# A change to a kernel

A Trainium2 kernel in raw Bass. Each change is traced through the code before it is run; then its result is given, and at the end why.

## The inputs

From the reference program:

~~~python
kernel_name = 'mk_gnn_ffn_d2_gnn_r16_4bb171'
~~~

The reference program's inputs, by name, type and shape:

~~~text
x: float32 [6250, 256]
src: int32 [100000]
dst: int32 [100000]
edge_attr_4: float32 [100000, 4]
edge_weight: float32 [100000]
L0_gnn_W1: float32 [256, 512]
L0_gnn_b1: float32 [512]
L0_gnn_W2: float32 [512, 256]
L0_gnn_b2: float32 [256]
L0_ffn_router_w: float32 [8, 256]
L0_ffn_w1: float32 [8, 256, 256]
L0_ffn_b1: float32 [8, 256]
L0_ffn_w2: float32 [8, 256, 256]
L0_ffn_b2: float32 [8, 256]
L1_gnn_mlp_w: float32 [5, 512, 256]
L1_gnn_mlp_b: float32 [5, 256]
L1_gnn_ew1: float32 [5, 1, 128]
L1_gnn_ew2: float32 [5, 3, 128]
L1_gnn_bn_g: float32 [5, 256]
L1_gnn_bn_b: float32 [5, 256]
L1_ffn_W_gat: float32 [256, 16]
L1_ffn_att_src: float32 [4, 4]
L1_ffn_att_dst: float32 [4, 4]
L1_ffn_b_gat: float32 [16]
L1_ffn_ln_gamma: float32 [16]
L1_ffn_ln_beta: float32 [16]
L1_ffn_W1: float32 [4, 256, 512]
L1_ffn_b1: float32 [4, 512]
L1_ffn_W2: float32 [4, 512, 256]
L1_ffn_b2: float32 [4, 256]
L1_ffn_edge_index: int32 [2, 65536]
~~~

## The kernel

This version passes the check below. Parts that the changes do not touch are left out, as marked.

~~~python
from contextlib import ExitStack
import concourse.bass as bass
from concourse import mybir
F32 = mybir.dt.float32
I32 = mybir.dt.int32
BF16 = mybir.dt.bfloat16
ALU = mybir.AluOpType
ACT = mybir.ActivationFunctionType
AX = mybir.AxisListType
ds = bass.ds
P = 128
N, D = 6250, 256
NT = -(-N // P)
NP = NT * P
FB = D // P
# ... lines 16 to 22 left out
GT = 7
# ... lines 24 to 30 left out
V = 8
LAYERS = 5
HEADS, XD = 4, 4
HX = HEADS * XD
XB = 8
# ... lines 36 to 39 left out
TW = D + 4
AW = HEADS + HX
TRI = 3 * HEADS
GAW = AW + TRI // 2
PAD_D = 24
# ... lines 45 to 48 left out
NC2 = chunks_of(E2)
# ... lines 50 to 53 left out
RA, RC, RD = 3, 6, 2
NQ = -(-E1T // SU) * SU
# ... lines 56 to 58 left out
    def __init__(self, eng, sem, base=0):
        self.eng, self.sem, self.n = eng, sem, base
    def __call__(self, ins, wait=True):
# ... lines 62 to 69 left out
class Space:
    def __init__(self, nc, ctx, sems, name):
        self.nc, self.ctx, self.sems, self.name = nc, ctx, sems, name
    def sb(self, name, shape, dt=F32):
        return self.ctx.enter_context(self.nc.sbuf_tensor(f"{self.name}_{name}", shape, dt))[:]
    def ps(self, name, shape):
        return self.ctx.enter_context(self.nc.psum_tensor(f"{self.name}_{name}", shape, F32))[:]
    def sem(self, name, dma=False, pool_dma=False):
        handle = self.nc.alloc_semaphore(f"{self.name}_{name}")
        if not pool_dma:
            self.sems.append(handle)
        if not (dma or pool_dma):
            self.nc.sync.sem_inc(handle, START)
        return handle
class Sort:
    def __init__(self, sp, sh, T, nchunks, key, rec, row, cw, one, cuts=()):
        parts, self.one = P, one
        self.sh, self.parts, self.T, self.nchunks = sh, parts, T, nchunks
        self.cuts = [0, *cuts, T]
        self.key, self.rec, self.row, self.cw = key, rec, row, cw
        self.win, self.pos = sp.sb("win", [parts, T]), sp.sb("pos", [parts, T])
        self.mask = [sp.sb(f"mask{j}", [parts, T]) for j in range(2)]
        self.rank = [sp.sb(f"rank{j}", [parts, T]) for j in range(2)]
        self.tmp_i, self.tmp_j = self.mask[1].bitcast(I32), self.rank[1].bitcast(I32)
        self.count, self.start = sp.sb("count", [parts, NT]), sp.sb("start", [P, NT])
        self.endcol, self.ends = sp.sb("endcol", [NT, 1]), sp.sb("ends", [P, NT + 1])
        self.len_i, self.len_j = sp.sb("len_i", [P, NT], I32), sp.sb("len_j", [P, NT], I32)
        self.len_f = sp.sb("len_f", [P, NT])
        self.after = sp.sb("after", [NT, nchunks])
        self.sums = sp.ps("sums", [P, 512])
        self.earlier, self.all = self.sums[:, 0:NT], self.sums[:, 64:64 + NT]
        self.endps = self.sums[0:NT, 128:129]
        self.cwps_all = sp.ps("cwps", [P, 1024])
        self.cwps = self.cwps_all[0:1, :]
        self.counted, self.ends_done = sp.sem("counted"), sp.sem("ends_done")
        self.link, self.summed, self.turned = sp.sem("link"), sp.sem("summed"), sp.sem("turned")
        self.after_done, self.winsum, self.rows_done = sp.sem("after_done"), sp.sem("winsum"), sp.sem("rows_done")
        self.part_done = sp.sem("part_done")
    def dve(self, nc, dve):
        sh, parts = self.sh, self.parts
# ... lines 110 to 116 left out
        before = link.n
# ... lines 118 to 142 left out
        sh = self.sh
# ... lines 144 to 152 left out
    def _place(self, nc, dve, link, t0, t1, more):
        sh, parts, n_t, before = self.sh, self.parts, t1 - t0, link.n
# ... lines 155 to 194 left out
    def pe(self, nc, pe):
        sh, parts = self.sh, self.parts
# ... lines 197 to 201 left out
        sh = self.sh
# ... lines 203 to 210 left out
class PackedSort(Sort):
    def __init__(self, sp, sh, T, key, rec, row, one, rows):
        tables = rows[PAIR_ROW:PAIR_ROW + 1, :].bitcast(I32)
        super().__init__(sp, sh, T, NQ, key, rec, row, tables[:, 0:NC1], one)
        self.slots, self.landed = tables[:, PAIR_SLOT:PAIR_SLOT + NC1], tables[:, PAIR_LAND:PAIR_LAND + NC1 // U]
        self.freed, self.work = tables[:, PAIR_FREE:PAIR_FREE + NQ // U], tables[:, PAIR_WORK:PAIR_WORK + NC1]
        self.pair_q, self.pair_w = rows[:, PAIR_Q:PAIR_Q + NC1], rows[:, PAIR_W:PAIR_W + NC1]
        self.wide = self.cwps_all
        self.marks, self.cum, self.low = sp.sb("marks", [P, 3, NT]), sp.sb("cum", [P, NT]), sp.sb("low", [P, NT])
        self.cols, self.split = sp.sb("cols", [NT, 3]), sp.sb("split", [NT, P])
        self.ended = sp.sb("ended", [NT, NC1])
        self.begun = self.after[:, 0:NQ // U]
        self.marked = sp.sem("marked")
    def _lengths(self, nc, link):
        link(nc.vector.tensor_copy(self.len_f, self.all))
    def _tables(self, nc, dve, link):
        sh, ends, row = self.sh, self.ends[:, 1:NT + 1], slice(PAIR_ROW, PAIR_ROW + 1)
        last, cut, begin = (self.marks[:, n, :] for n in range(3))
# ... lines 229 to 266 left out
        sh = self.sh
# ... lines 268 to 272 left out
        for n, by in enumerate((sh.ones[0:NT, :], self.split)):
# ... lines 274 to 281 left out
class Scatter:
    def __init__(self, sp, T, row, rec, table, last_lanes=P):
        self.T, self.row, self.rec, self.table, self.last_lanes = T, row, rec, table, last_lanes
        self.written = [sp.sem(f"written{h}", pool_dma=True) for h in range(RINGS)]
# ... lines 286 to 308 left out
class Gather:
    def __init__(self, sp, nchunks, edges, words, table, width, tracked=True, place=True):
        self.edges, self.words, self.table, self.width = edges, words, table, width
        self.turns = nchunks // SU
        self.rows = [sp.sb(f"rows{s}", [P, U, width]) for s in range(S)] if place else None
        self.here = [sp.sem(f"here{s}", pool_dma=True) for s in range(S)]
        self.used = sp.sem("used") if tracked else None
# ... lines 316 to 323 left out
class Aggregate:
    def __init__(self, sp, sh, g, edges, cw, agg, agge=None, place=True, by=None):
        self.by = by
        self.sh, self.g, self.edges, self.cw, self.agg, self.agge = sh, g, edges, cw, agg, agge
        self.hot = [sp.sb(f"hot{s}", [P, U, P]) for s in range(S)] if place else None
        self.turns = g.turns
        self.hot_ready = sp.sem("hot_ready")
        self.bank = [sp.ps(f"bank{u}", [P, 512]) for u in range(U)]
        self.added = [sp.sem(f"added{u}") for u in range(U)]
        if agge is not None:
            self.edge_added = sp.sem("edge_added")
# ... lines 335 to 379 left out
class FromList(Gather):
    def __init__(self, sp, nchunks, nodes, words, table, width, place):
        super().__init__(sp, nchunks, nodes, words, table, width, place=place)
        self.free = [sp.sem(f"free{s}") for s in range(S)]
# ... lines 384 to 391 left out
class PairAggregate(Aggregate):
    HALVES = 2
    def __init__(self, sp, sh, g, sort_tables, agg, agge, place, weight, listed, by, flat):
        rows = sort_tables[PAIR_ROW:PAIR_ROW + 1, :].bitcast(I32)
        super().__init__(sp, sh, g, None, rows[:, 0:NC1], agg, agge, place=False, by=by)
        self.turns, self.flat, self.listed = NC1 // SU, flat, listed
        self.slots, self.land = rows[:, PAIR_SLOT:PAIR_SLOT + NC1], rows[:, PAIR_LAND:PAIR_LAND + NC1 // U]
        self.free = rows[:, PAIR_FREE:PAIR_FREE + NQ // U]
        self.place, self.weight = place, weight
        self.near = [sp.sb(f"near{h}", [P, U, TW]) for h in range(self.HALVES)]
        self.attr = [sp.sb(f"attr{h}", [P, U, 4]) for h in range(self.HALVES)]
        self.raw = sp.sb("raw", [P, SU, RC])
        self.raw_here = [sp.sem(f"raw_here{s}", dma=True) for s in range(S)]
        self.landed, self.copied, self.attr_made = sp.sem("landed"), sp.sem("copied"), sp.sem("attr_made")
# ... lines 406 to 486 left out
class Ffn:
    def __init__(self, sp, sh, tok, E, HB, w1, b1, w2, b2, func, share, base, out):
        self.sh, self.tok, self.E, self.HB, self.func, self.share = sh, tok, E, HB, func, share
        self.base, self.out = base, out
        self.d = (w1, b1, w2, b2)
        self.w1, self.b1 = sp.sb("w1", [P, E, FB, HB * P]), sp.sb("b1", [P, E * HB])
        self.w2, self.b2 = sp.sb("w2", [P, E * HB, D]), sp.sb("b2", [P, E, D])
        self.nh = min(2, E)
        self.hid = [sp.sb(f"hid{j}", [P, HB, GW]) for j in range(self.nh)]
        self.acc = sp.sb("acc", [P, GT, D])
        self.pre = [sp.ps(f"pre{j}", [P, 2, 512]) for j in range(2)]
        self.y = [sp.ps(f"y{j}", [P, 512]) for j in range(4)]
        self.loaded = [sp.sem(f"loaded{e}", dma=True) for e in range(E)]
        self.pre_done = sp.sem("pre_done")
        self.act_done = [sp.sem(f"act_done{j}") for j in range(2)]
        self.y_done = sp.sem("y_done")
        self.y_used = [sp.sem(f"y_used{j}") for j in range(4)]
        self.base_here, self.link, self.stored = sp.sem("base_here", dma=True), sp.sem("link"), sp.sem("stored")
    def sp_load(self, nc, sp):
        w1, b1, w2, b2 = self.d
        sp.dma_start(self.b1, b1.rearrange("e (b p) -> p (e b)", p=P),
                     allow_slow_non_contiguous=True).then_inc(self.loaded[0], 16)
        sp.dma_start(self.b2, b2.partition_broadcast(P)).then_inc(self.loaded[0], 16)
        for e in range(self.E):
            sp.dma_start(self.w1[:, e], w1[e].rearrange("(f p) h -> p f h", p=P)).then_inc(self.loaded[e], 16)
            sp.dma_start(self.w2[:, e * self.HB:(e + 1) * self.HB],
                         w2[e].rearrange("(b p) d -> p b d", p=P)).then_inc(self.loaded[e], 16)
    FIRST, OTHER = 4 * 16, 2 * 16
    def sp(self, nc, sp):
# ... lines 516 to 529 left out
        sp.dma_start(self.out[at:at + whole * P, :].rearrange("(t p) d -> p t d", p=P),
                     self.acc[:, 0:whole, :]).then_inc(self.stored, 16)
        if rest:
            sp.dma_start(self.out[at + whole * P:at + rows, :], self.acc[0:rest, whole, :]).then_inc(self.stored, 16)
        sp.wait_ge(self.stored, START + NG * 16 + (16 if rest else 0))
    def pe(self, nc, pe):
        E, HB = self.E, self.HB
        def up(g, e):
            pe.wait_ge(self.loaded[e], self.OTHER if e else self.FIRST)
            for b in range(HB):
                j = b % 2
                pe.wait_ge(self.act_done[j], START + (g * E + e) * (HB // 2) + b // 2)
# ... lines 542 to 547 left out
        def down(g, e):
            for j in range(2):
                pe.wait_ge(self.act_done[j], START + (g * E + e + 1) * (HB // 2))
# ... lines 551 to 558 left out
        nc.tensor.sem_inc(self.y_done, self.nh * GT)
# ... lines 560 to 565 left out
    def act(self, nc, act):
        E, HB, nh = self.E, self.HB, self.nh
        act.wait_ge(self.loaded[0], self.FIRST)
        hold(act)
        for g in range(0, NG):
            for e in range(E):
                act.wait_ge(self.y_done, START + (g * E + e + 1) * GT)
                for b in range(HB):
                    act.wait_ge(self.pre_done, START + (g * E + e) * HB + b + 1)
                    nc.scalar.activation(self.hid[e % nh][:, b, :].rearrange("p (m n) -> p m n", m=2),
                                         self.pre[b % 2][:, :, 0:HW], self.func,
                                         bias=self.b1[:, e * HB + b:e * HB + b + 1]).then_inc(self.act_done[b % 2], 1)
    def dve(self, nc, dve):
        E = self.E
        dve.wait_ge(self.loaded[0], self.FIRST)
        hold(dve)
        for g in range(0, NG):
            dve.wait_ge(self.base_here, (g + 1) * 16)
            for e in range(E):
                for s in range(GT):
                    j = s % 4
                    n = len(range(j, GT, 4))
                    share = self.share[:, ds(g * GT + s, 1), e]
                    a = self.acc[:, s, :]
                    dve.wait_ge(self.y_used[j], START + (g * E + e) * n + s // 4)
                    nc.vector.scalar_tensor_tensor(a, self.b2[:, e, :], share, a, ALU.mult,
                                                   ALU.add).then_inc(self.link, 1)
                    dve.wait_ge(self.link, START + (g * E + e) * GT + s + 1)
                    dve.wait_ge(self.y_done, START + (g * E + e + self.nh) * GT + s + 1)
# ... lines 595 to 620 stand in the diff
        def load(g):
            j = g % 2
            if g > 1:
                sp.wait_ge(self.stored[j], g // 2 * 16)
            sp.dma_start(self.acc[j], group_rows(self.base, g)).then_inc(self.here[j], 16)
            for old, (table, _) in zip(self.old, self.parts):
                sp.dma_start(old[j], group_rows(table, g)).then_inc(self.here[j], 16)
        load(0)
        load(1)
        for g in range(NG - 1):
            sp.wait_ge(self.y_used, START + (g + 1) * GT)
            sp.dma_start(group_rows(self.out, g), self.acc[g % 2]).then_inc(self.stored[g % 2], 16)
            if g + 2 < NG:
                load(g + 2)
        j, at = (NG - 1) % 2, (NG - 1) * GW
        sp.wait_ge(self.y_used, START + NG * GT)
        sp.dma_start(self.out[at:at + whole * P, :].rearrange("(t p) d -> p t d", p=P),
                     self.acc[j][:, 0:whole, :]).then_inc(self.stored[j], 16)
        if rest:
            sp.dma_start(self.out[at + whole * P:at + rows, :],
                         self.acc[j][0:rest, whole, :]).then_inc(self.stored[j], 16)
        for k in range(2):
            sp.wait_ge(self.stored[k], (len(range(k, NG, 2)) + (1 if rest and k == j else 0)) * 16)
    def pe(self, nc, pe):
        HB = self.HB
        def up(g):
            for b in range(HB):
# ... lines 648 to 650 left out
                for m in range(2):
                    for f in range(FB):
                        ins = nc.tensor.matmul(self.pre[n % 2][:, m, 0:HW], self.w1[:, f, b * P:(b + 1) * P],
                                               self.tok[:, f, g * GW + m * HW:g * GW + (m + 1) * HW], start=(f == 0),
                                               stop=(f == FB - 1))
                ins.then_inc(self.pre_done, 1)
        def down(g):
            pe.wait_ge(self.act_done, START + (g + 1) * HB)
            for s in range(GT):
                n = g * GT + s
                if n > 3:
# ... lines 662 to 677 stand in the diff
            for b in range(self.HB):
                n = g * self.HB + b
                act.wait_ge(self.pre_done, START + n + 1)
                nc.scalar.activation(self.hid[g % 2][:, b, :].rearrange("p (m n) -> p m n", m=2),
                                     self.pre[n % 2][:, :, 0:HW], ACT.Gelu,
# ... lines 683 to 689 stand in the diff
            for n in range(terms):
                for s in range(GT):
                    a, t = acc[:, s, :], g * GT + s
                    if n:
                        dve.wait_ge(self.part_added, START + (g * terms + n - 1) * GT + s + 1)
                    if n + 1 < terms:
                        of, weight = self.old[n][g % 2][:, s, :], self.parts[n][1][:, t, :]
                    else:
                        of, weight = self.b2, self.share[:, t, :]
# ... lines 699 to 705 left out
class Norm:
    def __init__(self, sp, sh, src, normed=None, both=None, tok=None, head=None, head_out=None, add=None,
                 summed=None, depth=2):
        self.sh, self.src, self.normed, self.both, self.tok = sh, src, normed, both, tok
# ... lines 710 to 716 left out
        self.here = [sp.sem(f"here{j}", dma=True) for j in range(depth)]
        self.link, self.stored = sp.sem("link"), sp.sem("stored")
# ... lines 719 to 739 left out
    def sp(self, nc, sp):
        def load(g, j):
            sp.dma_start(self.x[j % self.depth], group_rows(self.src, g)).then_inc(self.here[j % self.depth], 16)
        def load_next(g, j):
            done = g + (2 - self.depth)
            sp.wait_ge(self.stored, START + done * (16 * self.stores))
# ... lines 746 to 864 left out
class Degree:
    COLS = 16
    def __init__(self, sp, sh, win, place, out, wincol, iota):
        self.sh, self.win, self.place, self.out = sh, win, place, out
        self.wincol, self.iota = wincol, iota
        self.pairs = E1T // (2 * self.COLS)
        self.rest = E1T - self.pairs * 2 * self.COLS
        bf = mybir.dt.bfloat16
        self.in_win = [sp.sb(f"in_win{j}", [P, self.COLS, NT], bf) for j in range(2)]
        self.in_place = [sp.sb(f"in_place{j}", [P, self.COLS, P], bf) for j in range(2)]
        self.low, self.dinv = sp.sb("low", [NT, P]), sp.sb("dinv", [NT, P])
        bank = sp.ps("bank", [P, 512])
        self.deg, self.col = bank[0:NT, 0:P], bank[:, P:P + NT]
        self.made, self.link = sp.sem("made"), sp.sem("link")
        self.counted = sp.sem("counted")
        self.some_done, self.root_done = sp.sem("some_done"), sp.sem("root_done")
        self.dinv_done, self.turned = sp.sem("dinv_done"), sp.sem("turned")
        self.stored = sp.sem("stored", dma=True)
    def _hots(self, nc, t, j, n):
        for to, numbers, of in ((self.in_win[j], self.wincol, self.win), (self.in_place[j], self.iota, self.place)):
# ... lines 885 to 890 left out
        sh, n = self.sh, self.COLS
# ... lines 892 to 934 left out
class Layers:
# ... lines 936 to 940 left out
    def __init__(self, sp, sh, scat, edges, pairs, table, mlp_w, mlp_b, ew1, ew2, bn_g, bn_b):
        self.sh, self.scat, self.d, self.table = sh, scat, (mlp_w, mlp_b, ew1, ew2, bn_g, bn_b), table
# ... lines 943 to 962 left out
        self.loaded, self.ew_clear = sp.sem("loaded", dma=True), sp.sem("ew_clear")
# ... lines 964 to 966 left out
        self.stored = [sp.sem(f"stored{n}") for n in range(3)]
# ... lines 968 to 972 left out
    def sp(self, nc, sp):
        mlp_w, mlp_b, ew1, ew2, bn_g, bn_b = self.d
        def weights(l):
            sp.dma_start(self.w, mlp_w[l].rearrange("(k p) d -> p k d", p=P)).then_inc(self.w_here, 16)
        weights(0)
        for to, src in ((self.b, mlp_b), (self.bn_g, bn_g), (self.bn_b, bn_b)):
            sp.dma_start(to, src.rearrange("l (f p) -> p (l f)", p=P),
                         allow_slow_non_contiguous=True).then_inc(self.loaded, 16)
        sp.wait_ge(self.ew_clear, START + 1)
        hold(sp)
        sp.dma_start(self.ewt[:, :, 0, 3], ew1.rearrange("l k p -> p (l k)"),
                     allow_slow_non_contiguous=True).then_inc(self.loaded, 16)
        for l in range(LAYERS):
            sp.dma_start(self.ewt[:, l, 1, 0:3], ew2[l].rearrange("k p -> p k"),
                         allow_slow_non_contiguous=True).then_inc(self.loaded, 16)
        for l in range(LAYERS):
            words = D if l else TW
# ... lines 990 to 1002 left out
        sh = self.sh
# ... lines 1004 to 1050 left out
        sh = self.sh
# ... lines 1052 to 1109 left out
    def dve(self, nc, dve):
        sh = self.sh
# ... lines 1112 to 1155 left out
        for l in range(LAYERS):
            node_rows(l)
            dve.wait_ge(self.cleared, START + (l + 1) * self.TILES)
            for n in range(3):
                dve.wait_ge(self.stored[n], START + (l + 1) * (self.STORED[n] * 16))
# ... lines 1161 to 1191 left out
class Shares:
    def __init__(self, sp, v, E, all_first, share):
        self.v, self.E, self.all_first, self.share = v, E, all_first, share
        self.rank, self.cmp, self.ex = (sp.sb(n, [P, NT, E]) for n in ("rank", "cmp", "ex"))
        self.most, self.total = sp.sb("most", [P, NT]), sp.sb("total", [P, NT])
        self.low_done, self.ex_done = sp.sem("gate_low"), sp.sem("gate_ex")
    def dve(self, nc, dve, link):
        E = self.E
# ... lines 1200 to 1216 left out
class Tail:
    EARLY, ALL = 2, 3
    HB = 4
    SETS = NC2 // U
    PER = SETS // NG
    UP, DOWN = 2 * HB, GT
    UNIT = UP + DOWN
    STEPS = NC2 // (V * NG)
    NEAR = [0, 2, 4, 6, None, 9, 10, 12, 13, 14]
# ... lines 1226 to 1233 stand in the diff
        flat = sh.agg.rearrange("p f n -> p (f n)")
        self.all = flat[:, 0:NC2 * AW].rearrange("p (c w) -> p c w", w=AW)
# ... lines 1236 to 1242 stand in the diff
        self.top, self.low = sp.sb("top", [P, NT, HEADS]), sp.sb("low", [P, NT, HEADS])
        self.sums = sp.sb("sums", [P, NT, AW])
# ... lines 1245 to 1251 left out
        spent = self.w1[self.EARLY - 1].rearrange("p f h -> p (f h)").bitcast(BF16)
        self.hot = [spent[:, h * V * P:(h + 1) * V * P].rearrange("p (u n) -> p u n", u=V) for h in range(2)]
# ... lines 1254 to 1257 left out
        self.b2q = early.bitcast(BF16)[:, 0:self.ALL * 3 * D].rearrange("p (e q d) -> p e q d", e=self.ALL, q=3)
        self.b2r = flat[0:3, NC2 * AW:NC2 * AW + self.ALL * D].rearrange("p (e d) -> p e d", e=self.ALL)
        self.b2s = sp.sb("b2s", [3, self.ALL, D], BF16)
# ... lines 1261 to 1263 left out
        self.pay, self.pay_rest = [sp.sb(f"pay{h}", [P, V, AW]) for h in range(2)], sp.sb("pay_rest", [P, V, AW])
        self.pay3 = [sp.sb(f"pay3_{h}", [P, 3, V, AW], BF16) for h in range(2)]
        self.node3 = sp.sb("node3", [P, NT, 3, 2 * HEADS], BF16)
        self.bank = [sp.ps(f"bank{h}", [P, 512]) for h in range(2)]
        self.tr = sp.ps("tr", [P, 512])
        self.pre = [sp.ps(f"pre{h}", [P, 512]) for h in range(2)]
# ... lines 1270 to 1276 stand in the diff
        (self.link, self.rows_ready, self.kept, self.cold_ready, self.maxed, self.hot2, self.turn_done,
         self.turn_kept, self.nodes_done, self.z_done, self.ex_done, self.split, self.pay_done, self.paid,
# ... lines 1279 to 1287 left out
        self.gate = Shares(sp, sp.sb("scores", [P, NT, XD]), XD, False, share)
    def pieces(self, j):
        total = self.EARLY * self.UNIT
        return [divmod(n, self.UNIT) for n in range(j * total // self.PER, (j + 1) * total // self.PER)]
# ... lines 1292 to 1299 stand in the diff
        for g in range(0, NG):
            for e in range(self.EARLY):
                sp.wait_ge(self.y_kept, START + (self.unit(g, e) + 1) * GT)
                hold(sp)
                sp.dma_start(group_rows(self.ys[e], g), self.keep).then_inc(self.y_stored, 16)
        for g in range(0, NG):
            sp.wait_ge(self.y_kept, START + (self.unit(g, self.EARLY) + 1) * GT)
            hold(sp)
            sp.dma_start(group_rows(self.ys[self.EARLY], g), self.keep).then_inc(self.y_stored, 16)
        sp.wait_ge(self.y_stored, START + NG * self.ALL * 16)
    def pool(self, nc, pool):
        nc.gpsimd.memset(self.sel_f, 1.0).then_inc(self.consts, 1)
        nc.gpsimd.iota(self.of_head_i, [[-1, HEADS]], base=0, channel_multiplier=1).then_inc(self.made, 1)
# ... lines 1313 to 1318 left out
        pool.wait_ge(self.stored, 16)
        hold(pool)
        for i in range(0, self.SETS // S):
            for s in range(S):
# ... lines 1323 to 1326 left out
                for u in range(U):
                    nc.gpsimd.indirect_dma_start(
                        out=self.rows[s][:, u, :], out_offset=None, in_=self.table,
                        in_offset=bass.IndirectOffsetOnAxis(
                            ap=self.edges[:, (i * S + s) * U + u, 0:1].bitcast(I32), axis=0)).then_inc(self.here[s], 16)
    def landed(self, eng, g, j):
        eng.wait_ge(self.here[j % S], (g * (self.PER // S) + j // S + 1) * (16 * U))
    def act(self, nc, act):
        sh = self.sh
# ... lines 1336 to 1343 left out
        def lift(g, j):
# ... lines 1345 to 1347 left out
            nc.scalar.copy(self.thirds[j % 2], self.rows[s][:, :, AW:GAW].bitcast(BF16)).then_inc(self.lifted, 1)
            nc.scalar.copy(self.all[:, ds(k * U, U), :], self.rows[s][:, :, 0:AW]).then_inc(self.kept, 1)
        def experts(g, pieces):
            for e, n in pieces:
                at = self.unit(g, e)
                if n < self.UP:
# ... lines 1354 to 1357 left out
                    nc.scalar.activation(self.hid[:, b, m * HW:(m + 1) * HW], self.pre[n % 2][:, 0:HW], ACT.Gelu,
                                         bias=self.b1[:, e * self.HB + b:e * self.HB + b + 1]).then_inc(self.gelu_done, 1)
# ... lines 1360 to 1400 left out
    def pe(self, nc, pe):
        sh = self.sh
# ... lines 1403 to 1499 left out
        pe.wait_ge(self.reduced, START + NC2 + 1)
# ... lines 1501 to 1509 left out
        to = self.top[:, ds(w, 1), :]
        nc.vector.tensor_tensor(to, to, red, ALU.max).then_inc(self.maxed, 1)
# ... lines 1512 to 1518 stand in the diff
        link(nc.vector.tensor_copy(self.sel, self.sel_f))
        link(nc.vector.tensor_scalar(self.of_head_i, self.of_head_i, HEADS - 1, None, ALU.bitwise_and))
        link(nc.vector.tensor_scalar(self.of_head, self.of_head_i, 0.0, None, ALU.is_equal))
        for n, to in ((0, self.row[:, :, 0:HEADS]), (1, self.node[:, :, 0:HEADS])):
            link(nc.vector.tensor_tensor(self.prod, self.h16, across(n), ALU.mult))
            link(nc.vector.tensor_reduce(to, by_head(self.prod), AX.X, ALU.add))
        link(nc.vector.tensor_copy(self.row[:, :, HEADS:AW], self.h16))
        source, rest = self.row[:, :, 0:HEADS], self.low
        thirds = self.row[:, :, AW:GAW].bitcast(BF16)
# ... lines 1528 to 1545 left out
        nc.vector.sem_inc(self.reduced, 1)
        nc.vector.sem_inc(self.consts, 1)
# ... lines 1548 to 1575 left out
        dve.wait_ge(self.maxed, START + NC2)
# ... lines 1577 to 1614 left out
        def add(k, h, last=False):
# ... lines 1616 to 1624 left out
        def step(k, h, last, first=False):
            rows = self.all[:, ds(k * V, V), :]
            parts = self.pn[h][:, 0:V * 6 * HEADS].rearrange("p (u q c) -> p u c q", u=V, q=3)
# ... lines 1628 to 1683 left out
class AddTurned:
    def __init__(self, sp, sh, table):
        self.sh, self.table = sh, table
        self.x = [sp.sb(f"x{j}", [P, D]) for j in range(2)]
        self.turn = sp.ps("turn", [P, 512])[:, 0:D]
        self.here = [sp.sem(f"here{j}", dma=True) for j in range(2)]
        self.turned, self.added = sp.sem("turned"), sp.sem("added")
    def sp(self, nc, sp):
        def load(t, j, n):
# ... lines 1693 to 1713 left out
        to = self.sh.agg[:, :, ds(t * P, P)]
        nc.vector.tensor_tensor(to, to, self.turn.rearrange("p (f n) -> p f n", f=FB), ALU.add).then_inc(self.added, 1)
class Spread:
    def __init__(self, sp, sh, take, numbers, pair_q, pair_w, place):
        self.sh, self.numbers, self.pair_q, self.pair_w, self.place = sh, numbers, pair_q, pair_w, place
        self.lane = take(P, 1)
        self.turned = [take(P, P) for j in range(2)]
        self.picks = [take(P, NC1) for j in range(2)]
        self.turn = sp.ps("turn", [P, 2, P])
        self.sums = sp.ps("sums", [P, 1024])
        self.numbered, self.flipped = sp.sem("numbered"), sp.sem("flipped")
        self.made, self.taken = sp.sem("made"), sp.sem("taken")
        self.parts = [(k, min(P, NQ - k)) for k in range(0, NQ, P)]
# ... lines 1727 to 1753 left out
def program(nc, x, src, dst, edge_attr_4, edge_weight, L0_gnn_W1, L0_gnn_b1, L0_gnn_W2, L0_gnn_b2, L0_ffn_router_w,
            L0_ffn_w1, L0_ffn_b1, L0_ffn_w2, L0_ffn_b2, L1_gnn_mlp_w, L1_gnn_mlp_b, L1_gnn_ew1, L1_gnn_ew2,
            L1_gnn_bn_g, L1_gnn_bn_b, L1_ffn_W_gat, L1_ffn_att_src, L1_ffn_att_dst, L1_ffn_b_gat, L1_ffn_ln_gamma,
            L1_ffn_ln_beta, L1_ffn_W1, L1_ffn_b1, L1_ffn_W2, L1_ffn_b2, L1_ffn_edge_index, out, last_phase=99):
    table = lambda name, shape: nc.dram_tensor(name, shape, F32, kind="Internal").ap()
    x0, xn0, x1, both1, x2, x3 = (table(n, [NP, D]) for n in ("x0", "xn0", "x1", "both1", "x2", "x3"))
# ... lines 1760 to 1762 left out
    nodesC, nodesD = table("nodesC", [NP, TW]), table("nodesD", [NP, GAW])
    parts_y = [table(f"part_y{e}", [NP, D]) for e in range(Tail.ALL)]
    lanes = lambda lst: lst.rearrange("(p c) w -> p (c w)", p=P)
    with ExitStack() as whole:
        sb = lambda name, shape, dt=F32: whole.enter_context(nc.sbuf_tensor(name, shape, dt))[:]
        sh = Shared()
        rows = sb("rows", [P, NP])
        cwD = rows[64:65, 0:NC2].bitcast(I32)
        sh.agge = rows[0:4, :]
        sh.h, sh.agg = sb("h", [P, FB, NP]), sb("agg", [P, FB, NP])
        sh.ident, sh.iota, sh.ones = (sb(n, [P, P]) for n in ("ident", "iota", "ones"))
        sh.wincol = sb("wincol", [P, NT])
        sh.scale, sh.shift, sh.dinv_col = sb("scale", [P, FB]), sb("shift", [P, FB]), sb("dinv_col", [P, NT])
        def cut(whole_tile):
            flat, at = whole_tile.rearrange("p f n -> p (f n)"), [0]
            def take(parts, *shape):
                n = 1
                for d in shape:
                    n *= d
                piece = flat[0:parts, at[0]:at[0] + n]
                at[0] += n
                return piece if len(shape) == 1 else piece.rearrange("p (t w) -> p t w", w=shape[1])
            return take
        take = cut(sh.h)
# ... lines 1787 to 1789 left out
        recD, rowD = sb("recD", [P, E2T, RD]), sb("rowD", [P, E2T], I32)
# ... lines 1791 to 1793 left out
        take = cut(sh.agg)
        src_sb, dst_sb = take(P, E1T).bitcast(I32), take(P, E1T).bitcast(I32)
        sh.chunkrow, sh.below = take(P, NC1), take(P, P)
# ... lines 1797 to 1810 left out
        def setup(space):
            sp_ = space("in")
# ... lines 1813 to 1816 left out
            src_here, loaded = sp_.sem("src_here", dma=True), sp_.sem("loaded", dma=True)
            stored, listA_here = sp_.sem("stored", dma=True), sp_.sem("listA_here", dma=True)
            const, padded, recs, ready = (sp_.sem(n) for n in ("const", "padded", "recs", "ready"))
            ended = sp_.sem("ended")
            def load(sp, to, of, done):
# ... lines 1822 to 1948 left out
        def first_sums(space):
            sp_ = space("sums")
            edges = sp_.sb("edges", [P, NC1, RA])
# ... lines 1952 to 1954 left out
            here, zeroed = sp_.sem("here", dma=True), sp_.sem("zeroed")
            with nc.Block() as block:
                @block.sync
                def _(sp):
                    sp.dma_start(edges.rearrange("p c w -> p (c w)"), lanes(listA)).then_inc(here, 16)
# ... lines 1960 to 1968 left out
                def _(dve):
                    nc.vector.memset(sh.agg, 0.0).then_inc(zeroed, 1)
# ... lines 1971 to 1979 left out
                def _(pe):
                    nc.tensor.sem_inc(g.used, AHEAD)
# ... lines 1982 to 1987 left out
                            add.pe(nc, pe, i, j)
                    turn(NT - 1)
# ... lines 1990 to 2000 stand in the diff
                    ffn.act(nc, act)
                @block.tensor
                def _(pe):
                    ffn.pe(nc, pe)
                @block.vector
                def _(dve):
                    if ones is not None:
                        tile, done = ones
                        nc.vector.memset(tile, 1.0).then_inc(done, 1)
                        dve.wait_ge(done, START + 1)
                    ffn.dve(nc, dve)
                if pool_part is not None:
                    @block.gpsimd
                    def _(pool):
                        pool_part(pool)
        def first_ffn(space):
            sp_ = space("one")
            share = sp_.sb("share", [P, NT, 1])
            one = lambda a: a.rearrange("(o k) m -> o k m", o=1)
            row = lambda a: a.rearrange("(o m) -> o m", o=1)
            ffn = Ffn(space("ffn"), sh, sh.agg, 1, 4, one(L0_gnn_W1), row(L0_gnn_b1), one(L0_gnn_W2), row(L0_gnn_b2),
                      ACT.Relu, share, x0, x1)
            dense(space, ffn, lambda pool: scatC.pool(nc, pool, PARTS_C[0], sum(PARTS_C[:2])),
                  (share, sp_.sem("done")))
        def first_mixture(space):
            sp_ = space("mix")
            share = sp_.sb("share", [P, NT, XB])
            with ExitStack() as part:
                space2 = lambda n: Space(nc, part, sp_.sems, "mix_" + n)
# ... lines 2030 to 2033 left out
                head_here, link, done = q.sem("head_here", dma=True), q.sem("link"), q.sem("done")
                with nc.Block() as block:
                    @block.sync
                    def _(sp):
                        for f in range(FB):
                            sp.dma_start(head[:, f, :], L0_ffn_router_w[:, f * P:(f + 1) * P].rearrange(
                                "e p -> p e"), allow_slow_non_contiguous=True).then_inc(head_here, 16)
# ... lines 2041 to 2057 left out
            ffn = Ffn(space("ffn"), sh, sh.agg, XB, 2, L0_ffn_w1, L0_ffn_b1, L0_ffn_w2, L0_ffn_b2, ACT.Gelu, share,
# ... lines 2059 to 2064 left out
        def messages(space):
            sp_ = space("msg")
            edges = sp_.sb("edges", [P, NQ], I32)
            place, weight = sp_.sb("place", [P, NC1]), sp_.sb("weight", [P, NC1])
            sh.dinv_row = sp_.sb("dinv_row", [P, NP])
            here = sp_.sem("here", dma=True)
            with ExitStack() as part:
                space2 = lambda n: Space(nc, part, sp_.sems, "msg_" + n)
                norm = Norm(space2("norm"), sh, x2, tok=sh.h)
                take = cut(sh.agg)
# ... lines 2075 to 2077 left out
                with nc.Block() as block:
                    @block.sync
                    def _(sp):
                        sp.dma_start(listed.rearrange("p c w -> p (c w)"), lanes(listC)).then_inc(here, 16)
                        sp.dma_start(sh.dinv_row, dinv.rearrange("t p -> (t p)").partition_broadcast(P)).then_inc(here, 16)
# ... lines 2083 to 2120 left out
                @block.vector
                def _(dve):
                    layers.dve(nc, dve)
# ... lines 2124 to 2129 stand in the diff
                h16, edges = q.sb("h16", [P, NT, HX]), q.sb("edges", [P, NC2 + PAD_D, RD])
# ... lines 2131 to 2136 stand in the diff
                    head = space3("head").sb("w", [P, FB, HX])
                    norm = Norm(space3("norm"), sh, x2, tok=sh.h, head=head, head_out=h16, add=sh.h, summed=x3)
                    with nc.Block() as block:
                        @block.sync
                        def _(sp):
                            sp.dma_start(head, L1_ffn_W_gat.rearrange("(f p) m -> p f m", p=P)).then_inc(here, 16)
                            sp.dma_start(b1, L1_ffn_b1[0:Tail.ALL].rearrange("e (b p) -> p (e b)", p=P),
                                         allow_slow_non_contiguous=True).then_inc(here, 16)
                            sp.dma_start(b2, L1_ffn_b2[0:Tail.ALL].partition_broadcast(3)).then_inc(here, 16)
                            for e in range(Tail.ALL):
# ... lines 2147 to 2152 stand in the diff
                                         lanes(listD)).then_inc(edges_here, 16)
                            sp.wait_ge(edges_here, 16)
                        @block.gpsimd
                        def _(pool):
                            nc.gpsimd.memset(edges[:, NC2:NC2 + PAD_D, :].bitcast(I32), N)
                            scatD.pool(nc, pool, PART_D + NORM_D + FIRST_D + sum(PER_D), E2T)
                            scatD.pool_done(pool)
                            nc.gpsimd.sem_inc(listed, 1)
# ... lines 2161 to 2164 left out
                        def _(pe):
                            pe.wait_ge(here, (3 + 2 * Tail.ALL) * 16)
                            norm.pe(nc, pe)
# ... lines 2168 to 2181 stand in the diff
                    @block.scalar
                    def _(act):
                        tail.act(nc, act)
                    @block.tensor
                    def _(pe):
                        tail.pe(nc, pe)
# ... lines 2188 to 2197 stand in the diff
            phase(name, build)
_INS = ['x', 'src', 'dst', 'edge_attr_4', 'edge_weight', 'L0_gnn_W1', 'L0_gnn_b1', 'L0_gnn_W2', 'L0_gnn_b2',
        'L0_ffn_router_w', 'L0_ffn_w1', 'L0_ffn_b1', 'L0_ffn_w2', 'L0_ffn_b2', 'L1_gnn_mlp_w', 'L1_gnn_mlp_b',
        'L1_gnn_ew1', 'L1_gnn_ew2', 'L1_gnn_bn_g', 'L1_gnn_bn_b', 'L1_ffn_W_gat', 'L1_ffn_att_src', 'L1_ffn_att_dst',
        'L1_ffn_b_gat', 'L1_ffn_ln_gamma', 'L1_ffn_ln_beta', 'L1_ffn_W1', 'L1_ffn_b1', 'L1_ffn_W2', 'L1_ffn_b2',
# ... lines 2203 to 2218 left out
~~~

## The check

Each version is built for the chip and then run in the instruction-level simulator with its race detector on. The run must end, and the outputs must be finite and agree with the reference within bounds. A version can fail by a data race, a semaphore race, a deadlock, NaN or inf, wrong values, a read of memory that it has not written, or a refusal by the build. The simulator fills memory that was never written with NaN and refuses most reads of bytes that still belong to an earlier tile.

## Change 1, to the kernel above

~~~diff
--- before.py
+++ after.py
@@ -595,26 +595,18 @@
                     nc.vector.scalar_tensor_tensor(a, self.y[j][:, 0:D], share, a, ALU.mult,
                                                    ALU.add).then_inc(self.y_used[j], 1)
 class LastFfn:
-    def __init__(self, sp, sh, tok, HB, w1, b1, w2, b2, share, base, out, parts, take):
-        self.tok, self.HB, self.d, self.share, self.base, self.out = tok, HB, (w1, b1, w2, b2), share, base, out
+    def __init__(self, sp, sh, tok, HB, weights, share, base, out, parts, take):
+        self.tok, self.HB, self.share, self.base, self.out = tok, HB, share, base, out
+        self.w1, self.b1, self.w2, self.b2 = weights
         self.parts = parts
-        tiles = [take(P, GT, D) for _ in range(7)] + [sp.sb("tile", [P, GT, D])]
+        tiles = [take(P, GT, D) for _ in range(6)] + [sp.sb(f"tile{n}", [P, GT, D]) for n in range(2)]
         self.acc, self.old = tiles[0:2], [tiles[2 + 2 * n:4 + 2 * n] for n in range(len(parts))]
-        self.w1, self.w2 = sp.sb("w1", [P, FB, HB * P]), sp.sb("w2", [P, HB, D])
-        self.b1, self.b2 = sp.sb("b1", [P, HB]), sp.sb("b2", [P, D])
         self.hid = [sp.sb(f"hid{j}", [P, HB, GW]) for j in range(2)]
         self.pre = [sp.ps(f"pre{j}", [P, 2, 512]) for j in range(2)]
         self.y = [sp.ps(f"y{j}", [P, 512]) for j in range(4)]
-        self.loaded = sp.sem("loaded", dma=True)
         self.here, self.stored = ([sp.sem(f"{n}{j}", dma=True) for j in range(2)] for n in ("here", "stored"))
         self.pre_done, self.act_done, self.y_done = sp.sem("pre_done"), sp.sem("act_done"), sp.sem("y_done")
         self.y_used, self.part_added, self.link = sp.sem("y_used"), sp.sem("part_added"), sp.sem("link")
-    def sp_load(self, nc, sp):
-        w1, b1, w2, b2 = self.d
-        sp.dma_start(self.w1, w1.rearrange("(f p) h -> p f h", p=P)).then_inc(self.loaded, 16)
-        sp.dma_start(self.b1, b1.rearrange("(b p) -> p b", p=P), allow_slow_non_contiguous=True).then_inc(self.loaded, 16)
-        sp.dma_start(self.w2, w2.rearrange("(b p) d -> p b d", p=P)).then_inc(self.loaded, 16)
-        sp.dma_start(self.b2, b2.partition_broadcast(P)).then_inc(self.loaded, 16)
     def sp(self, nc, sp):
         rows = self.out.shape[0] - (NG - 1) * GW
         whole, rest = rows // P, rows % P
@@ -662,16 +654,14 @@
                     pe.wait_ge(self.y_used, START + n - 3)
                 for b in range(HB):
                     ins = nc.tensor.matmul(self.y[n % 4][:, 0:D], self.hid[g % 2][:, b, s * P:(s + 1) * P],
-                                           self.w2[:, b, :], start=(b == 0), stop=(b == HB - 1))
+                                           self.w2[b], start=(b == 0), stop=(b == HB - 1))
                 ins.then_inc(self.y_done, 1)
-        pe.wait_ge(self.loaded, 4 * 16)
         up(0)
         for g in range(NG):
             if g + 1 < NG:
                 up(g + 1)
             down(g)
     def act(self, nc, act):
-        act.wait_ge(self.loaded, 4 * 16)
         for g in range(NG):
             if g > 1:
                 act.wait_ge(self.y_done, START + (g - 1) * GT)
@@ -683,7 +673,6 @@
                                      bias=self.b1[:, b:b + 1]).then_inc(self.act_done, 1)
     def dve(self, nc, dve):
         terms = len(self.parts) + 1
-        dve.wait_ge(self.loaded, 4 * 16)
         for g in range(NG):
             acc = self.acc[g % 2]
             dve.wait_ge(self.here[g % 2], (g // 2 + 1) * 16 * terms)
@@ -1226,8 +1215,8 @@
     FAR = [1, 3, 5, 7, 8, None, 11, None, None, None]
     assert STEPS * V * NG == NC2 and STEPS == len(NEAR) == len(FAR)
     assert PER * NG == SETS and PER % S == 0
-    def __init__(self, sp, sh, h16, table, edges, cw, share, d, weights, ys, room):
-        self.sh, self.h16, self.table, self.edges, self.cw, self.d = sh, h16, table, edges, cw, d
+    def __init__(self, sp, sh, h16, table, edges, cw, share, att, weights, ys, room):
+        self.sh, self.h16, self.table, self.edges, self.cw = sh, h16, table, edges, cw
         self.share, self.ys = share, ys
         self.w1, self.w2, self.b1, self.b2 = weights
         self.pairs = NC2 // (2 * V)
@@ -1236,7 +1225,7 @@
         self.hid = room[:, 0:self.HB * GW].rearrange("p (b n) -> p b n", b=self.HB)
         self.keep = room[:, self.HB * GW:(self.HB + FB) * GW].rearrange("p (t d) -> p t d", t=GT)
         self.rows = [sp.sb(f"rows{s}", [P, U, GAW]) for s in range(S)]
-        self.att = sp.sb("att", [P, 5, HX])
+        self.att = att
         self.row = sp.sb("row", [P, NT, GAW])
         self.prod = sp.sb("prod", [P, NT, HX])
         self.node = sp.sb("node", [P, NT, 2 * HEADS])
@@ -1270,7 +1259,7 @@
         self.y = [sp.ps(f"y{h}", [P, 512]) for h in range(2)]
         halves = lambda bank: [bank[:, 0:D], bank[:, D:2 * D]]
         self.pt, self.pn, self.pd = self.tr.bitcast(BF16), halves(self.bank[0]), [self.bank[1], sp.ps("paid", [P, 512])]
-        self.loaded, self.stored = sp.sem("loaded", dma=True), sp.sem("stored", dma=True)
+        self.stored = sp.sem("stored", dma=True)
         self.here = [sp.sem(f"here{s}", pool_dma=True) for s in range(S)]
         names = ("link", "rows_ready", "kept", "cold_ready", "maxed", "hot2", "turn_done", "turn_kept",
                  "nodes_done", "z_done", "ex_done", "split", "pay_done", "paid", "summed")
@@ -1292,8 +1281,6 @@
     def unit(self, g, e):
         return g * self.EARLY + e if e < self.EARLY else NG * self.EARLY + g
     def sp(self, nc, sp):
-        for n, src in enumerate(self.d):
-            sp.dma_start(self.att[:, n, :], src.partition_broadcast(P)).then_inc(self.loaded, 16)
         sp.wait_ge(self.rows_ready, START + 1)
         hold(sp)
         sp.dma_start(self.table.rearrange("(t p) w -> p t w", p=P), self.row).then_inc(self.stored, 16)
@@ -1512,7 +1499,6 @@
     def dve(self, nc, dve):
         sh = self.sh
         link = Chain(dve, self.link)
-        dve.wait_ge(self.loaded, 5 * 16)
         across = lambda n: self.att[:, n:n + 1, :].to_broadcast([P, NT, HX])
         by_head = lambda x: x.rearrange("p t (h x) -> p t h x", h=HEADS)
         dve.wait_ge(self.made, START + 2)
@@ -1990,11 +1976,12 @@
                     add.pe(nc, pe, NT // 2, 0)
                     for i in range(NT, g.turns):
                         turn(i)
-        def dense(space, ffn, pool_part=None, ones=None):
+        def dense(space, ffn, pool_part=None, ones=None, load=True):
             with nc.Block() as block:
                 @block.sync
                 def _(sp):
-                    ffn.sp_load(nc, sp)
+                    if load:
+                        ffn.sp_load(nc, sp)
                     ffn.sp(nc, sp)
                 @block.scalar
                 def _(act):
@@ -2124,6 +2111,12 @@
         def last_mixture(space):
             sp_ = space("gat")
             share = sp_.sb("share", [P, NT, XD])
+            spent, half = recD.rearrange("p t w -> p (t w)"), FB * 4 * P
+            end, words = sh.agg.rearrange("p f n -> p (f n)"), rowD.bitcast(F32)
+            assert FB * NP - 2 * D >= NC2 * AW + Tail.ALL * D and FB * NP - 2 * D >= 6 * GT * D
+            last = [spent[:, 0:half].rearrange("p (f h) -> p f h", f=FB), sp_.sb("last_b1", [P, 4]),
+                    [words[:, D:2 * D], end[:, FB * NP - D:FB * NP], end[:, FB * NP - 2 * D:FB * NP - D],
+                     sp_.sb("last_w2", [P, D])], words[:, 0:D]]
             with ExitStack() as part:
                 space2 = lambda n: Space(nc, part, sp_.sems, "gat_" + n)
                 q = space2("in")
@@ -2131,6 +2124,10 @@
                 w1 = [q.sb(f"w1_{e}", [P, FB, Tail.HB * P]) for e in range(Tail.ALL)]
                 w2 = [q.sb(f"w2_{e}", [P, Tail.HB, D]) for e in range(Tail.ALL)]
                 b1, b2 = q.sb("b1", [P, Tail.ALL * Tail.HB]), q.sb("b2", [3, Tail.ALL, D])
+                att = q.sb("att", [P, 5, HX])
+                vectors = [L1_ffn_att_src.rearrange("h x -> (h x)"), L1_ffn_att_dst.rearrange("h x -> (h x)"),
+                           L1_ffn_b_gat, L1_ffn_ln_gamma, L1_ffn_ln_beta]
+                later, last_here = q.sem("later", dma=True), q.sem("last_here", dma=True)
                 here, edges_here, listed = q.sem("here", dma=True), q.sem("edges_here", dma=True), q.sem("listed")
                 with ExitStack() as part1:
                     space3 = lambda n: Space(nc, part1, sp_.sems, "gat_" + n)
@@ -2147,6 +2144,9 @@
                                 sp.dma_start(w1[e], L1_ffn_W1[e].rearrange("(f p) h -> p f h", p=P)).then_inc(here, 16)
                                 sp.dma_start(w2[e], L1_ffn_W2[e].rearrange("(b p) d -> p b d", p=P)).then_inc(here, 16)
                             norm.sp(nc, sp)
+                            for n, vector in enumerate(vectors):
+                                sp.dma_start(att[:, n, :], vector.partition_broadcast(P)).then_inc(later, 16)
+                            sp.wait_ge(later, len(vectors) * 16)
                             sp.wait_ge(listed, START + 1)
                             hold(sp)
                             sp.dma_start(edges[:, 0:NC2, :].rearrange("p c w -> p (c w)"),
@@ -2168,14 +2168,20 @@
                         @block.vector
                         def _(dve):
                             norm.dve(nc, dve)
-                tail = Tail(space2("att"), sh, h16, nodesD, edges, cwD, share,
-                            [L1_ffn_att_src.rearrange("h x -> (h x)"), L1_ffn_att_dst.rearrange("h x -> (h x)"),
-                             L1_ffn_b_gat, L1_ffn_ln_gamma, L1_ffn_ln_beta], (w1, w2, b1, b2), parts_y,
+                tail = Tail(space2("att"), sh, h16, nodesD, edges, cwD, share, att, (w1, w2, b1, b2), parts_y,
                             rows[:, NC1:NP])
                 with nc.Block() as block:
                     @block.sync
                     def _(sp):
+                        w1_, b1_, w2_, b2_ = last
+                        sp.dma_start(w1_, L1_ffn_W1[Tail.ALL].rearrange("(f p) h -> p f h", p=P)).then_inc(last_here, 16)
+                        sp.dma_start(b1_, L1_ffn_b1[Tail.ALL].rearrange("(b p) -> p b", p=P),
+                                     allow_slow_non_contiguous=True).then_inc(last_here, 16)
+                        for b in range(4):
+                            sp.dma_start(w2_[b], L1_ffn_W2[Tail.ALL][b * P:(b + 1) * P, :]).then_inc(last_here, 16)
+                        sp.dma_start(b2_, L1_ffn_b2[Tail.ALL].partition_broadcast(P)).then_inc(last_here, 16)
                         tail.sp(nc, sp)
+                        sp.wait_ge(last_here, 7 * 16)
                     @block.gpsimd
                     def _(pool):
                         tail.pool(nc, pool)
@@ -2188,10 +2194,9 @@
                     @block.vector
                     def _(dve):
                         tail.dve(nc, dve)
-            ffn = LastFfn(space("ffn"), sh, sh.h, 4, L1_ffn_W1[Tail.ALL], L1_ffn_b1[Tail.ALL], L1_ffn_W2[Tail.ALL],
-                          L1_ffn_b2[Tail.ALL], share[:, :, Tail.ALL:XD], x3, out,
+            ffn = LastFfn(space("ffn"), sh, sh.h, 4, last, share[:, :, Tail.ALL:XD], x3, out,
                           [(parts_y[e], share[:, :, e:e + 1]) for e in range(Tail.ALL)], cut(sh.agg))
-            dense(space, ffn)
+            dense(space, ffn, load=False)
         phases = [("p1", setup), ("p2", place_first), ("p3", first_sums), ("p4", first_ffn), ("p5", first_mixture),
                   ("p6", messages), ("p7", last_mixture)]
         for name, build in phases[:last_phase]:
~~~

### Trace

1. The diff, hunk by hunk.
 - LastFfn.__init__ takes finished tiles `w1, b1, w2, b2`; six tiles come from `take`, two are fresh; `loaded` and `sp_load` go.
 - LastFfn.pe reads `self.w2[b]`; the `loaded` waits of pe, act and dve go.
 - Tail takes `att` ready-made; its `loaded` semaphore, the five loads in `sp` and the dve wait go.
 - `dense` gains `load=True`.
 - last_mixture builds `last` from recD, rowD, the end of sh.agg and two fresh tiles; it adds `att`, `vectors`, `later` and `last_here`.
 - The norm block's sync loads att and waits; the tail block's sync makes seven loads and waits at its end.
 - LastFfn is built with `last` and run with `load=False`.

2. Sizes. NT = 49, NP = 6272, FB = 2, so agg has FB*NP = 12544 words a partition. `STEPS * V * NG == NC2` with `len(NEAR)` = 10 and V = 8 gives NC2 = 80*NG. GT = 7 and NT = 49 agree with NG = 7, so NC2 = 560. AW = 4 + 16 = 20, hence NC2*AW = 11200, and ALL*D = 768. The new assert compares 12544 - 512 = 12032 with 11968, and with 6*7*256 = 10752. Both hold, the first by 64 words.

3. LastFfn's tile list. `take` gives six tiles of 1792 words, agg words 0 to 10751, and two fresh tiles make eight. `acc = tiles[0:2]`, and `old` takes [2:4], [4:6] and [6:8] for three parts. All eight exist. The agg weights sit at 12032 to 12287 and 12288 to 12543, so the loads of acc and old never touch w2[1] or w2[2]. No overlap.

4. Shapes of `last`. w1: `half = FB*4*P` = 1024, viewed as [P, 2, 512]; LastFfn reads `self.w1[:, f, b*P:(b+1)*P]` with b up to 3, ending at 512. b1 is [P, 4]. w2 is four [P, 256] views, and `self.w2[b]` feeds a matmul whose output is `[:, 0:D]`. b2 is rowD words 0 to 255, and w2[0] is words 256 to 511. The dtype is F32 throughout: recD by default, rowD by `bitcast(F32)`. The moving operand is SBUF fp32 from partition 0, as before.

5. Do recD and rowD have the columns? Words 0 to 1023 of recD need E2T of at least 512, and rowD needs the same 512. E2T's definition is left out. NC2 = 560 is about E2T plus up to one partial chunk for each of 49 windows, then rounded, which places E2T near 512 without fixing it. No printed line shows a shortage, so no finding rests here; it stays a residual risk.

6. Who else uses recD and rowD? scatD scatters them. In the norm block the pool runs `scatD.pool(... E2T)`, then `scatD.pool_done(pool)`, then `sem_inc(listed, 1)`; sync waits `listed` at START + 1 before loading edges. The last scatter part is therefore issued and waited for there. Tail gets `edges`, a separate `q.sb`, and cwD in `rows[64:65]`. The new writes to recD and rowD are issued in the following block, so the scatter's source reads lie behind that pool wait.

7. Does the tail use the end of agg while the DMAs fill it? Printed uses: `self.all` is words 0 to 11199; `b2r` is partitions 0 to 2, words 11200 to 11967. The DMAs land from 12032. `hid` and `keep` lie in `rows[:, NC1:NP]`, and `hot` in w1. Lines 1245 to 1257 are partly left out; the printed ones show no third slice of `flat`. The norm block's printed arguments use sh.h, not sh.agg. No collision is visible.

8. Who writes att before dve reads it? Five loads in the norm block, `then_inc(later, 16)`, then `sp.wait_ge(later, len(vectors) * 16)` = 80. The total equals all five completions, and the Trainium skill's page on DMA says that only the full count means all data landed. Tail's dve reads att in the next block, after sync has passed that wait. Is the crossing between blocks enough? The passing code relies on the same crossing: `here` is waited in the norm block by pe, while Tail's act reads b1 in the next block with only the tail's own waits printed. The shape [P, 5, HX] and the order of the five vectors are unchanged.

9. Who writes `last` before LastFfn reads it? Increments on `last_here`: w1 one, b1 one, w2 four, b2 one, so seven times 16 = 112. `sp.wait_ge(last_here, 7 * 16)` comes after `tail.sp`, inside the tail block. LastFfn's pe, act and dve run in the block that `dense` opens afterwards. The removed waits at 4*16 had covered the four old loads; this one wait covers all seven. `load=False` skips the `sp_load` that no longer exists, while first_ffn keeps the default True and its Ffn keeps `sp_load`.

10. Could the new lines stall? The seven DMAs are issued before tail.sp's first wait on `rows_ready` and need no semaphore. In the norm block the wait on `later` depends only on five loads already issued and stands after norm.sp; the pool does not wait on it in the printed lines. The wait on last_here needs only its own loads. There is no cycle.

11. Semaphores and bases. `later` and `last_here` are `dma=True`, so START is not added, and waits of 80 and 112 count from 0. Each is counted by one kind of wait at its full total. Two semaphores go and two come, through spaces that share sp_.sems. Names: q is space "in", so att is gat_in_att, apart from Tail's gat_att_ names.

12. Space. During the tail, growth is last_b1 (16 bytes) plus last_w2 (1024), with att merely moved; the norm block also carries att's 320. In LastFfn, 9232 bytes of weights go, one 7168-byte tile and 1040 bytes come. The growth is small and the full total cannot be formed from the printed lines.

13. Values. `L1_ffn_W1[Tail.ALL]`, b1, W2 and b2 all take expert 3, as the old call did; W2 rows b*P to (b+1)*P go to w2_[b], the same layout as the old "(b p) d -> p b d". share and parts are unchanged.

14. Weighing. No step found an unordered access, a miscount or a stale read. The riskiest new access is the DMA into the end of agg, with recD, beside the running tail; the assert with 64 words to spare closes the first, and `scatD.pool_done(pool)` the second. What remains is a build refusal from the undisclosed E2T or the SBUF total. The forecast is that the version passes.

Verdict before the run: it passes the check (chance of passing: 83 in 100).

### Result

The version failed with a semaphore race.

~~~text
SemaphoreRace: Activation (I-236615) waits for semaphore $214 p7_ffn_pre_done >= 2, which can be met by SP (I-236553) (incremented it to 1), PE (I-236680) (incremented it to 2) and also by PE (I-236680) (incremented it to 2), PE (I-236684) (incremented it to 3): on hardware the wait may pass after either.
~~~

## Trying a fix

Activation waits for `p7_ffn_pre_done` at 2, START + 1 for n = 0, so START is 1. It counts SP's increment to 1, made by `Space.sem`, and PE I-236680's to 2. PE I-236684's, to 3, could replace SP's: I-236680 and I-236684 are likely the first two groups of `up(0)`, and nothing holds them behind SP's START. The change removed `pe.wait_ge(self.loaded, 4 * 16)`; it covered weights, but also ordered PE after DMAs that SP issues behind its START increments. A repair can restore that order before `up(0)`. `here[0]` serves: `load(0)` adds 16 for acc and each old table, and its next increments come after PE's work. Activation then inherits the order through `pre_done`; dve already waits on `here`. In Tail, dve still starts from a counted wait, on `made`.

~~~diff
--- before.py
+++ after.py
@@ -657,4 +657,5 @@
                                            self.w2[b], start=(b == 0), stop=(b == HB - 1))
                 ins.then_inc(self.y_done, 1)
+        pe.wait_ge(self.here[0], (len(self.parts) + 1) * 16)
         up(0)
         for g in range(NG):
~~~

PE now starts after four DMAs that SP issues behind every START increment, so no early PE increment can stand in for one. The count is 4 * 16 = 64. `load(2)` is issued only after `y_used` shows the first group done, hence after PE's wait, and `load(0)` waits for nothing, so no cycle forms. No space is added. The remaining risk is a similar race in Tail's dve, which lost its wait too and rests partly on left-out lines. Chance of passing: 87 in 100.

The patched version passed the check.

The pass confirms that PE's wait on `here[0]` closes the reported race; the patched version was not run on a chip. It cures the fault with more order than needed: `up(0)` reads neither acc nor the old tables, yet now waits for group 0's four loads, so that overlap is given up. The text's "likely" rests on left-out lines of `up`. Tail's dve needed no mending for this check.

## Why change 1 failed

The message gives the rule: one wait must not be met by different sets of increments. Before the change, the `wait_ge(self.loaded, 4 * 16)` lines kept it, since SP issues those loads behind its START increments. PE's own wait was enough here, because its increments are the ones that the wait could count in SP's place.

On a chip a late SP increment only lowers the count, so this wait would pass late, with the first matmuls already finished. Harm from this pair is not shown; not run.

The trace in hindsight. Step 9 is true of the data but fell short: "The removed waits at 4*16 had covered the four old loads; this one wait covers all seven." It counted only the data and not the order those waits gave. Step 11 mentioned START only to say that `dma=True` semaphores lack it, and never asked what orders the increment for `pre_done`. In `Ffn`, which keeps its `loaded` waits, that order still stands.

Step 8 rested the block crossing on "The passing code relies on the same crossing", which proves nothing about START increments issued after the tail's block. Step 10 looked for stalls only; a wait that passes by another route was not tested. Step 14 is the false one, with "What remains is a build refusal": the unordered START increments remained too. The patched version built and passed, so neither E2T nor the SBUF total was short; steps 5 and 12 hold.

To carry over. When a data wait is removed, list every increment it also ordered: here the waits on `loaded` kept PE and Activation behind SP's START increment of the very semaphores that they then raise or count.
